# A change to a kernel

A Trainium2 kernel in raw Bass. Each change is traced through the code before it is run; then its result is given, and at the end why.

## The inputs

From the reference program:

~~~python
kernel_name = 'mk_flamingo_gated_d1_seqx_r8_a998d9'
~~~

The reference program's inputs, by name, type and shape:

~~~text
x: float32 [4, 256, 256]
ctx_1024: float32 [4, 256, 128]
g_xattn: float32 [1]
g_ffn: float32 [1]
L0_xattn_in_proj_w: float32 [256, 128]
L0_xattn_conv_w: float32 [256, 4]
L0_xattn_conv_b: float32 [256]
L0_xattn_x_proj_w: float32 [40, 256]
L0_xattn_dt_proj_w: float32 [256, 8]
L0_xattn_dt_proj_b: float32 [256]
L0_xattn_A_log: float32 [256, 16]
L0_xattn_D: float32 [256]
L0_ffn_gate_w: float32 [256, 8]
L0_ffn_w0: float32 [8, 256, 512]
L0_ffn_w1: float32 [8, 256, 512]
L0_ffn_wo: float32 [8, 512, 256]
L0_ffn_decoder_segment_ids: int32 [4, 256]
L0_ffn_decoder_positions: int32 [4, 256]
~~~

## The kernel

This version passes the check below. Parts that the changes do not touch are left out, as marked.

~~~python
from contextlib import ExitStack
import numpy as np
import concourse.bass as bass
from concourse import mybir
F32 = mybir.dt.float32
F32R = mybir.dt.float32r
I32 = mybir.dt.int32
U32 = mybir.dt.uint32
ALU = mybir.AluOpType
ACT = mybir.ActivationFunctionType
AX_X = mybir.AxisListType.X
P = 128
B, L, DX = 4, 256, 256
DM, DI, DS, DC, DR = 128, 256, 16, 4, 8
E, MH, TOPK = 8, 512, 2
TOK = B * L
NBLK = TOK // P
NQ = 2
QB = B // NQ
QT = QB * L
QBLK = QT // P
NT = NQ * DS * 2
# ... lines 23 to 26 left out
TURN_X_AT, X_OUT_AT, BASE_AT, BASE_OUT_AT = (25, 25, 46, 54), (30, 30, 51, 59), (31, 60, 61), 36
ADD_X_AT, ADD_GZ_AT, X2_OUT_AT = (37, 38), (39, 40), (44, 45)
ROUTER_AT, LOGITS_AT, STATS_AT, MEAN_AT = (47, 48), 53, (46, 47, 48, 49, 51), 57
# ... lines 30 to 43 stand in the diff
C_RING = 4
def build(nc, x, ctx_1024, g_xattn, g_ffn, in_proj_w, conv_w, conv_b, x_proj_w, dt_proj_w, dt_proj_b,
          A_log, D, gate_w, w0, w1, wo, out):
    stack = ExitStack()
    with stack:
        def sb(name, shape, dt=F32):
            return stack.enter_context(nc.sbuf_tensor(name, shape, dt))
        def sem(name):
            return stack.enter_context(nc.semaphore(name))
        at_W = -(-nc.sbuf_base // 32) * 32
        W0 = sb("W0", [P, E, 2, MH])
        W1 = sb("W1", [P, E, 2, MH])
        WO = sb("WO", [P, E, 4, DX])
        at_W0_hi = nc.sbuf_base
        early = sb("early", [P, E * 2 * MH])
        taken = [0]
        def early_part(n):
            taken[0] += n
            return early[:, taken[0] - n:taken[0]]
        ctx_sb = early_part(NBLK * DM).rearrange("p (t d) -> p t d", t=NBLK)
# ... lines 64 to 66 left out
        sp_relu, sp_ln, sp_rest = ([early_part(QT) for h in range(2)] for _ in range(3))
        flat = lambda t: t.rearrange("p a b -> p (a b)")
        for terms, buf in ((sp_relu, flat(ctx_sb)), (sp_ln, tapw.rearrange("p h k d -> p (h k d)")), (sp_rest, flat(ctxT))):
            terms += [buf[:, h * QT:(h + 1) * QT] for h in range(2)]
        inw = early_part(2 * DM).rearrange("p (h d) -> p h d", h=2)
        inwT = early_part(2 * P)
        assert taken[0] <= E * 2 * MH
        at_W1_hi = nc.sbuf_base
        free_W1 = sb("free_W1", [P, 6, 2, MH])
        BC = sb("BC", [P, NQ, QT], F32R)
        xT = sb("xT", [P, 2, QT])
        assert at_W1_hi - at_W0_hi == nc.sbuf_base - at_W1_hi == E * 2 * MH * 4
        in_WO = lambda n: WO[:, 2 * n:2 * n + 2, :, :]
        delta_sb, du_sb = (in_WO(n).rearrange("p e k n -> p (e k n)").rearrange("p (q h t) -> p q h t", q=NQ, h=2) for n in (0, 1))
        zs = in_WO(2).rearrange("p e k n -> p (e k n)").rearrange("p (t d) -> p t d", t=NBLK)
        C_rep = in_WO(3).rearrange("p e k n -> p (e k n)").rearrange("p (r t) -> p r t", r=C_RING)
        sel = sb("sel", [P, 2 * DS], F32R)
        at_dA = nc.sbuf_base
        dA = sb("dA", [P, 2, QT])
        at_states = nc.sbuf_base
        states = sb("states", [P, RING, QT])
        at_hC = nc.sbuf_base
        hC = sb("hC", [P, 2, QT])
        at_u = nc.sbuf_base
        u = sb("u", [P, NQ, 2, QT])
        xn = u[:, :, :, :].rearrange("p q h t -> p (q h t)").rearrange("p (t d) -> p t d", t=NBLK)
        at_xs = nc.sbuf_base
        xs = sb("xs", [P, NBLK, DX])
        x_cols = xs[:, :, :].rearrange("p t (d k) -> p t k d", k=2)
        z_cols = zs.rearrange("p t (l r) -> p t r l", r=2)
        ident = sb("ident", [P, P])
        ones = sb("ones", [P, P])
        scaled_id = sb("scaled_id", [P, P])
        before = sb("before", [P, P])
# ... lines 101 to 106 left out
        neg_id = sb("neg_id", [P, P])
# ... lines 108 to 117 left out
        lg = sb("lg", [P, QT])
        xproj_sb = lg[0:DR + 2 * DS, 0:DX]
        diag_D = lg[:, DX:2 * DX].rearrange("p (h e) -> p h e", h=2)
# ... lines 121 to 160 left out
        def overlay(name, shape, offset):
            return nc.alloc_sbuf_tensor_at(name, shape, F32R, offset=offset)
        x_tile = [hC[:, 0, i * DX:(i + 1) * DX] for i in range(2)]
        row_hot = overlay("row_hot", [P, NQ * TOPK * QBLK, P], at_states)
        slot_w = overlay("slot_w", [P, 2, NQ * TOPK * QBLK, COLS], at_dA)
# ... lines 166 to 177 stand in the diff
        PD = [stack.enter_context(nc.psum_tensor(f"PD{i}", [P, 512], F32)) for i in range(2)]
        PU = [stack.enter_context(nc.psum_tensor(f"PU{i}", [P, 512], F32)) for i in range(2)]
        PY = stack.enter_context(nc.psum_tensor("PY", [P, 2, QT], F32))
        PZ = [stack.enter_context(nc.psum_tensor(f"PZ{i}", [P, 512], F32)) for i in range(2)]
        bank = [PD[0][:, :], PD[1][:, :], PU[0][:, :], PU[1][:, :], PY[:, 0, :], PY[:, 1, :], PZ[0][:, :], PZ[1][:, :]]
        xprojT_ps = [bank[3][:, h * 64:h * 64 + DR + 2 * DS] for h in range(2)]
        dtwT_ps = [bank[3][0:DR, (h + 1) * P:(h + 2) * P] for h in range(2)]
        gate_sum = bank[3][:, 3 * P + 8:3 * P + 8 + E]
        dt_w_ps = bank[6]
        inwT_ps = bank[0][:, 0:2 * P]
        XI = {(0, 0): bank[0], (1, 0): bank[2], (1, 1): bank[5]}
        CONV = bank[1]
        DRAW = [bank[i] for i in (6, 7, 6, 7)]
        XD = [bank[i][0:BC_LO + 2 * DS, :] for i in (4, 7)]
        DEC, BCR = bank[0:2], bank[2:4]
# ... lines 193 to 199 stand in the diff
        tapw_ok, ctxT_ps, ctxT_ok, ctxT_act, tapT_ps, tapT_ok = map(sem, ("tapw_ok", "ctxT_ps", "ctxT_ok", "ctxT_act", "tapT_ps", "tapT_ok"))
        smallT_ps, small_ok, Aexp_ok, Aneg_ok, sel_ok = map(sem, ("smallT_ps", "small_ok", "Aexp_ok", "Aneg_ok", "sel_ok"))
        tanh_ok, stats_ok, ln_var, rstd_ok, nmr_ok, zs_ok = map(sem, ("tanh_ok", "stats_ok", "ln_var", "rstd_ok", "nmr_ok", "zs_ok"))
        inwT_ps_ok, inwT_ok, xi_ps = map(sem, ("inwT_ps_ok", "inwT_ok", "xi_ps"))
        taps_ok = {(q, h): sem(f"taps_ok{q}{h}") for q, h in ((0, 0), (1, 0), (1, 1))}
        conv_ps, u_ok, xd_ps, dt_ok, bc_hi, bc_lo, draw_ps, abs_ok, relu_ok, sp_exp_ok, sp_ln_ok, one_plus, rest_ok = map(
            sem, ("conv_ps", "u_ok", "xd_ps", "dt_ok", "bc_hi", "bc_lo", "draw_ps", "abs_ok", "relu_ok", "sp_exp_ok", "sp_ln_ok",
                  "one_plus", "rest_ok"))
        delta_ok, du_ok = sem("delta_ok"), sem("du_ok")
        delta_ps, delta_copied, du_pool = map(sem, ("delta_ps", "delta_copied", "du_pool"))
        dec_clear, b_ps, c_ps, c_ok = sem("dec_clear"), sem("b_ps"), sem("c_ps"), sem("c_ok")
        diag_ok, gz_ok, x2_ps, logits_ok = sem("diag_ok"), sem("gz_ok"), sem("x2_ps"), sem("logits_ok")
        exp_done, dbu_done, scan_done, hc_done, y_done = map(sem, ("exp_done", "dbu_done", "scan_done", "hc_done", "y_done"))
        row_i_ok = sem("row_i_ok")
        x_stored, row_hot_ok, slot_id_ok, table_ps, y_at_ok, x_at_ok = map(
            sem, ("x_stored", "row_hot_ok", "slot_id_ok", "table_ps", "y_at_ok", "x_at_ok"))
        x2_ok, stats2_ok, ln_var2, rstd2_ok, nmr2_ok, xn_ok, logit_ps = map(
            sem, ("x2_ok", "stats2_ok", "ln_var2", "rstd2_ok", "nmr2_ok", "xn_ok", "logit_ps"))
        gc_ok, xT_turned, xT_kept, base_ps, base_kept = map(
# ... lines 219 to 226 stand in the diff
        neg_ok = sem("neg_ok")
        eps_ok = sem("eps_ok")
        dtwT_ok, dt_w_made, dt_w_ok, first_tap, base_ok = map(sem, ("dtwT_ok", "dt_w_made", "dt_w_ok", "first_tap", "base_ok"))
        base_pool, relu_act = sem("base_pool"), sem("relu_act")
        x_in = [sem("x_in0"), sem("x_in1")]
        xT_ps, xT_ok, g_ps, u_ps, silu_ok, hid_ok, hidT_ps, hidT_ok, hidT_split, WO_ok, WO_split, y_ps, y_sb = map(
            sem, ("xT_ps", "xT_ok", "g_ps", "u_ps", "silu_ok", "hid_ok", "hidT_ps", "hidT_ok", "hidT_split", "WO_ok", "WO_split",
                  "y_ps", "y_sb"))
        y_out = [sem("y_out0"), sem("y_out1")]
        slot_hot_ok, wts_ok, slot_w_ok, w_at_ps, w_at_ok = map(sem, ("slot_hot_ok", "wts_ok", "slot_w_ok", "w_at_ps", "w_at_ok"))
        stored = sem("stored")
        block = stack.enter_context(nc.Block())
# ... lines 239 to 250 stand in the diff
            sp.dma_start(inw, in_proj_w.rearrange("(p h) d -> p h d", p=P)).then_inc(ld["inw"], 16)
            for q in range(NQ):
                sp.dma_start(xs[:, q * QBLK:(q + 1) * QBLK, :].rearrange("p (b r) d -> p b r d", r=2),
                             x[q * QB:(q + 1) * QB].rearrange("b (p r) d -> p b r d", p=P)).then_inc(ld[f"x{q}"], 16)
            sp.dma_start(gate_sb[:, :, :], gate_w.rearrange("(p k) e -> p k e", p=P)).then_inc(ld["gate"], 16)
            sp.dma_start(Aneg[:, :, :], A_log.rearrange("(p h) n -> p h n", p=P)).then_inc(ld["A"], 16)
            for i, gv in enumerate((g_xattn, g_ffn)):
                sp.dma_start(gates[:, i:i + 1], gv.rearrange("(a n) -> a n", a=1).to_broadcast((P, 1))).then_inc(ld["gates"], 16)
            sp.wait_ge(ld["small"], 16 * 2)
            sp.wait_ge(ld["cols"], 16 * 3)
            sp.wait_ge(ld["gate"], 16)
            sp.wait_ge(ld["x1"], 16)
            for e in range(E):
                sp.dma_start(W1[:, e, :, :], w1[e].rearrange("(k p) m -> p k m", p=P)).then_inc(ld["w1"], 16)
            for e in range(E):
                sp.dma_start(W0[:, e, :, :], w0[e].rearrange("(k p) m -> p k m", p=P)).then_inc(ld["w0"], 16)
            def store_rows(q):
                sp.wait_ge(xn_ok, QBLK * (q + 1))
                sp.dma_start(x_rows[q * QT:(q + 1) * QT, :].rearrange("(b p r) d -> p b r d", p=P, r=2),
                             xn[:, q * QBLK:(q + 1) * QBLK, :].rearrange("p (b r) d -> p b r d", r=2)).then_inc(x_stored, 16)
            def store_x2(q):
                sp.wait_ge(x2_ok, (q + 1) * QB)
                sp.dma_start(out[q * QT:(q + 1) * QT, :].rearrange("(b p r) d -> p b r d", p=P, r=2),
                             xs[:, q * QBLK:(q + 1) * QBLK, :].rearrange("p (b r) d -> p b r d", r=2)).then_inc(stored, 16)
            def load_WO(n):
                for e in range(2 * n, 2 * n + 2):
                    sp.dma_start(WO[:, e, :, :], wo[e].rearrange("(k p) n -> p k n", p=P)).then_inc(ld["wo"], 16)
            store_x2(0)
            sp.wait_ge(hc_done, NT - 1)
            sp.wait_ge(exp_done, NT)
            sp.wait_ge(dbu_done, NT)
            load_WO(0)
            load_WO(1)
            sp.wait_ge(last_hc, 1)
            load_WO(3)
            store_rows(0)
            sp.wait_ge(x2_ps, NQ * QB)
# ... lines 288 to 290 left out
            for i in range(2):
                sp.wait_ge(y_out[i], 16 * ((SLOTS + 1 - i) // 2))
        @block.gpsimd
        def _(pool):
            pool.memset(ident[:, :], 0.0).then_inc(consts, 1)
            pool.wait_ge(consts, 1)
            pool.affine_select(out=ident[:, :], in_=ident[:, :], compare_op=ALU.not_equal, fill=1.0, base=0,
# ... lines 298 to 300 left out
            pool.tensor_tensor(sel[:, :], ident[:, BC_HI:BC_HI + 2 * DS], ident[:, BC_LO:BC_LO + 2 * DS], ALU.add).then_inc(sel_ok, 1)
# ... lines 302 to 314 left out
            for q in range(NQ):
                pool.iota(result_id[:, q, :, :].rearrange("p k (b r) -> p k b r", r=2), pattern=[[0, TOPK], [L, QB], [1, 2]], base=q * QT + 1,
# ... lines 317 to 320 left out
            pool.memset(neg_id[:, :], 0.0).then_inc(neg_ok, 1)
            pool.wait_ge(neg_ok, 1)
            pool.affine_select(out=neg_id[:, :], in_=neg_id[:, :], compare_op=ALU.not_equal, fill=-1.0, base=0,
# ... lines 324 to 326 left out
            for h in range(2):
                pool.tensor_scalar(diag_D[:, h, :], ident[:, :], cols[:, 2, h:h + 1], None, ALU.mult).then_inc(diag_ok, 1)
            pool.wait_ge(relu_act, 1)
            pool.wait_ge(rest_ok, 2)
            pool.tensor_tensor(sp_relu[1], sp_relu[1], sp_rest[1], ALU.subtract).then_inc(base_pool, 1)
            def drive_input(c):
# ... lines 333 to 341 stand in the diff
                    pool.wait_ge(c_ok, pair + 1)
                    pool.wait_ge(scan_done, n + 1)
# ... lines 344 to 351 stand in the diff
                        pool.wait_ge(mean_neg, 1)
                        pool.tensor_scalar(nmr[:, 0:QBLK], nmr[:, 0:QBLK], -1.0, None, ALU.mult).then_inc(nmr2_pool, 1)
            times_C(0, DU_AT[0])
            drive_input(2)
# ... lines 356 to 363 stand in the diff
                if s >= 2:
                    pool.wait_ge(xT_ps, s - 1)
                pool.indirect_dma_start(out=x_tile[s % 2], out_offset=None, in_=x_rows,
# ... lines 367 to 371 left out
            for s in range(SLOTS):
# ... lines 373 to 377 left out
                pool.indirect_dma_start(out=out, out_offset=bass.IndirectOffsetOnAxis(ap=y_at[:, s:s + 1], axis=0),
                                        in_=y_tile[s % 2], in_offset=None, compute_op=ALU.add).then_inc(y_out[s % 2], 16)
        @block.scalar
        def _(act):
# ... lines 382 to 388 left out
            act.activation(inwT, inwT_ps, ACT.Copy).then_inc(inwT_ok, 1)
            act.wait_ge(ctxT_ps, 2 * QB * NQ)
            act.wait_ge(ctxT_ok, 1)
            act.activation(ctxT[:, QB:, DC - 1:].rearrange("p b (l r) -> p b r l", r=2),
                           bank[5].rearrange("p (b r l) -> p b r l", b=QB, r=2), ACT.Copy).then_inc(ctxT_act, 1)
            act.wait_ge(tapT_ps, 1)
            act.activation(tapwT[:, 1, :, :].rearrange("p k e -> p (k e)"), bank[7], ACT.Copy).then_inc(tapT_ok, 1)
            act.wait_ge(ld["convw"], 16)
            def start_taps(q, h):
                act.wait_ge(xi_ps, 2 * q + h - (1 if q else 0) + 1)
                act.activation(u[:, q, h, :], XI[q, h], ACT.Copy, scale=convw[:, h, DC - 1:DC]).then_inc(first_tap, 1)
            def root_first(q):
# ... lines 401 to 404 left out
                act.activation(rstd[:, 0, cut], std[:, 0, cut], ACT.Exp, scale=-0.5).then_inc(rstd_ok, 1)
            start_taps(0, 0)
            act.wait_ge(smallT_ps, 1)
            act.activation(dtwT[:, :, :].rearrange("r h e -> r (h e)"), bank[3][0:DR, P:3 * P], ACT.Copy).then_inc(dtwT_ok, 1)
# ... lines 409 to 413 left out
            act.activation(dt_w.rearrange("p h e -> p (h e)"), dt_w_ps, ACT.Copy).then_inc(dt_w_ok, 1)
            for h in range(2):
                src = xprojT_ps[h][:, DR:DR + 2 * DS].rearrange("p (o n) -> p o n", o=1).to_broadcast((P, 2, 2 * DS))
                act.activation(xprojT[:, h, BC_HI:].rearrange("p (r n) -> p r n", r=2), src, ACT.Copy).then_inc(small_ok, 1)
            def normed(blocks):
                act.wait_ge(nmr2_ok if blocks[0] else nmr2_pool, 1)
                for i in blocks:
                    act.activation(xn[:, i, :], xs[:, i, :], ACT.Identity, bias=nmr[:, i:i + 1],
                                   scale=rstd[:, 1, i:i + 1]).then_inc(xn_ok, 1)
            def x2_out(b):
                act.wait_ge(x2_ps, b + 1)
                act.activation(xs[:, 2 * b:2 * b + 2, :].rearrange("p t d -> p (t d)"), PZ[b % QB][:, :], ACT.Copy).then_inc(x2_ok, 1)
            def delta_out(c):
                act.wait_ge(delta_ps, c - 1)
                act.activation(delta[c], DRAW[c], ACT.Copy).then_inc(delta_copied, 1)
            def x_out(q, k):
                act.wait_ge(xT_turned, 2 * q + k + 1)
                if q:
                    act.wait_ge(base_ps, q)
                act.activation(xT[:, k, :], PZ[k][:, :], ACT.Copy).then_inc(xT_kept, 1)
            def base_out(q):
# ... lines 435 to 441 stand in the diff
                if c == 1:
                    act.wait_ge(conv_ps, 1)
# ... lines 444 to 446 left out
            def silu_z(i):
                act.activation(zs[:, i, :], xs[:, i, :], ACT.Silu, bias=nmr[:, i:i + 1],
                               scale=rstd[:, 0, i:i + 1]).then_inc(zs_ok, 1)
# ... lines 450 to 466 left out
            def plus_one(c):
                act.wait_ge(relu_act, c)
                act.wait_ge(sp_exp_ok, c + 1)
                act.activation(DRAW[c], sp_exp[c], ACT.Identity, bias=1.0).then_inc(one_plus, 1)
            def exponent(c):
                act.wait_ge(abs_ok, c + 1)
                act.activation(sp_exp[c], sp_exp[c], ACT.Exp, scale=-1.0).then_inc(sp_exp_ok, 1)
# ... lines 474 to 478 left out
            def rows_hi(q):
                act.wait_ge(xd_ps, q + 1)
                act.wait_ge(consts, 3)
                act.activation(BC[0:BC_LO + 2 * DS, q, :], XD[q], ACT.Copy).then_inc(bc_hi, 1)
            def decay(at, end):
                for n in range(at, end):
# ... lines 485 to 490 left out
                    if n in DELTA_AT:
                        delta_out(2 + DELTA_AT.index(n))
                    if n == ROOT_AT:
# ... lines 494 to 509 stand in the diff
                            act.wait_ge(hc_done, 2 * (pair - C_RING + 1))
                        act.activation(C_rep[:, pair % C_RING, :], BCR[(pair + 1) % 2], ACT.Copy).then_inc(c_ok, 1)
                    act.wait_ge(delta_copied if q else delta_ok, h + 1)
                    if n >= 2:
                        act.wait_ge(scan_done, n - 1)
                    act.activation(DEC[n % 2].rearrange("p (b l) -> p b l", b=QB)[:, :, 1:L],
                                   delta[2 * q + h].rearrange("p (b l) -> p b l", b=QB)[:, :, 1:L],
                                   ACT.Exp, scale=Aneg[:, h, pair % DS:pair % DS + 1]).then_inc(exp_done, 1)
            def root(q):
# ... lines 519 to 523 left out
                act.activation(rstd[:, 1, cut], std[:, 1, cut], ACT.Exp, scale=-0.5).then_inc(rstd2_ok, 1)
# ... lines 525 to 558 left out
            decay(16, NT)
            base_out(1)
            act.wait_ge(exp_done, NT)
            act.preload_act_table_set("silu_and_others")
            for i in (QBLK, QBLK + 2, QBLK + 1, QBLK + 3):
                silu_z(i)
            act.preload_act_table_set("natural_log_exp_and_others")
# ... lines 566 to 584 stand in the diff
            act.wait_ge(stored, 16 * NQ)
            def xT_out(s, i):
                act.wait_ge(xT_ps, s + 1)
# ... lines 588 to 593 stand in the diff
                    act.wait_ge(hidT_ps, s - 1)
                act.activation(hid[:, i, :], bank[i][:, :], ACT.Silu).then_inc(silu_ok, 1)
            def hidT_out(s, i):
# ... lines 597 to 599 left out
                act.activation(hidT_hi[:, :, :].rearrange("p k t -> p (k t)"), bank[4 + i], ACT.Copy).then_inc(hidT_ok, 1)
            def WO_out(s, i):
                expert = act.value_load(slot_tab[0:1, bass.ds(s, 1)], min_val=0, max_val=E - 1)
                if not (isinstance(s, int) and s < 2):
                    act.wait_ge(y_ps, s - 1)
                for h in range(2):
                    cut = slice(2 * h, 2 * h + 2)
                    act.activation(WO_hi[i][:, cut, :].rearrange("p k n -> p (k n)"),
                                   WO[:, bass.ds(expert, 1), cut, :].rearrange("p o k n -> p (o k n)"), ACT.Copy).then_inc(WO_ok, 1)
            def y_out_of_bank(s, i, reused):
# ... lines 610 to 612 left out
                act.activation(y_tile[i], bank[7][:, i * DX:(i + 1) * DX], ACT.Copy,
                               scale=w_at[:, bass.ds(s, 1)]).then_inc(y_sb, 1)
# ... lines 615 to 640 left out
        def _(pe):
            pe.wait_ge(consts, 2)
            for _ in range(8):
                pe.matmul(bank[3][:, 0:P], ident[:, :], ident[:, :], start=True, stop=True)
            pe.wait_ge(ld["ctx"], 16)
            for t in range(NBLK):
                pe.transpose(bank[4 + t // 4][:, (t % 4) * P:(t % 4 + 1) * P], ctx_sb[:, t, :], ident[:, :]).then_inc(ctxT_ps, 1)
            pe.wait_ge(ld["inw"], 16)
            for h in range(2):
                mm = pe.transpose(inwT_ps[:, h * P:(h + 1) * P], inw[:, h, :], ident[:, :])
            mm.then_inc(inwT_ps_ok, 1)
            pe.wait_ge(tapw_ok, DC)
            for k in range(DC):
                mm = pe.transpose(bank[7][:, k * P:(k + 1) * P], tapw[:, 1, k, :], ident[:, :])
# ... lines 655 to 664 left out
            for h in range(2):
                pe.transpose(dtwT_ps[h], dtw_sb[:, h, :], ident[:, :])
# ... lines 667 to 700 left out
            def spread_B(pair):
# ... lines 702 to 704 left out
                pe.matmul(BCR[pair % 2], sel[:, pair % DS:pair % DS + 1].to_broadcast((P, P)), BC[:, pair // DS, :], start=True, stop=True).then_inc(b_ps, 1)
            def spread_C(pair):
# ... lines 707 to 709 left out
                pe.matmul(BCR[(pair + 1) % 2], sel[:, DS + pair % DS:DS + pair % DS + 1].to_broadcast((P, P)), BC[:, pair // DS, :], start=True, stop=True).then_inc(c_ps, 1)
            def sum_states(n):
# ... lines 712 to 717 left out
                if n == NT - 1:
                    pe.wait_ge(last_hc, 1)
                else:
                    pe.wait_ge(hc_done, n + 1)
                pe.matmul(PY[:, h, :], ident[:, :], hC[:, n % 2, :], start=False, stop=(m == DS - 1)).then_inc(y_done, 1)
# ... lines 723 to 730 left out
            def delta_sum(c, part):
# ... lines 732 to 737 left out
                else:
                    pe.wait_ge(sp_ln_ok, c + 1)
                    pe.matmul(DRAW[c], ident[:, :], sp_ln[c], start=False, stop=True).then_inc(delta_ps, 1)
            def turn_x(q, k):
# ... lines 742 to 745 left out
                else:
                    pe.wait_ge(delta_copied, 2)
# ... lines 748 to 750 left out
            def base_logits(q, r):
# ... lines 752 to 755 left out
                if r == QBLK - 1:
                    mm.then_inc(base_ps, 1)
            def add_x(q, r):
# ... lines 759 to 762 left out
                for l in range(2):
                    pe.matmul(PZ[r][:, l * DX:(l + 1) * DX], ident[:, :], xs[:, q * QBLK + 2 * r + l, :], start=(l == 0), stop=False)
# ... lines 765 to 781 left out
            def ranks():
                pe.wait_ge(mask_ok, 1)
                pe.matmul(RANKS[:, 0:E * NBLK], before[:, :], mask[:, :, :].rearrange("p e t -> p (e t)"), start=True, stop=False)
                pe.wait_ge(mask_sum, 1)
                pe.matmul(COUNT[:, 0:E], ones[:, :], upto[:, :, NBLK - 1], start=True, stop=True).then_inc(count_ps, 1)
# ... lines 787 to 834 left out
                through(at, BASE_AT[1 + r // 2] + 1)
                base_logits(1, r)
                at = BASE_AT[1 + r // 2] + 1
# ... lines 838 to 850 stand in the diff
            for r in range(QB):
                add_gz(1, r)
            pe.wait_ge(dbu_done, NT)
            pe.wait_ge(c_ok, NT // 2)
            ranks()
# ... lines 856 to 865 stand in the diff
                if j % 4 == 0:
# ... lines 867 to 881 stand in the diff
                    pe.wait_ge(xT_split, s)
# ... lines 883 to 890 stand in the diff
                    mm = pe.matmul(dest[i][:, :], x[i][:, k, :], w[:, bass.ds(expert, 1), k, :].rearrange("p o m -> p (o m)"),
# ... lines 892 to 905 stand in the diff
                    pe.wait_ge(w_at_ok, 2)
                else:
                    pe.wait_ge(hidT_split, s - 1)
                for k in range(4):
                    mm = pe.transpose(bank[4 + i][:, k * P:(k + 1) * P], hid[:, i, k * P:(k + 1) * P], ident[:, :])
                mm.then_inc(hidT_ps, 1)
            def down(s, i):
# ... lines 913 to 916 left out
                for n, (x, w) in enumerate(((hidT_hi, WO_hi[i]), (hidT_hi, WO_lo[i]), (hidT_lo, WO_hi[i]))):
# ... lines 918 to 921 left out
                    for k in range(4):
                        mm = pe.matmul(bank[7][:, i * DX:(i + 1) * DX], x[:, k, :], w[:, k, :],
# ... lines 924 to 927 left out
            def step(s, i, loaded, turn=True, nxt=True):
# ... lines 929 to 932 left out
                hid_turn(s, i)
                if nxt:
# ... lines 935 to 951 stand in the diff
            with pe.Fori(0, (SLOTS - 5) // UNROLL) as t:
                for j in range(UNROLL):
# ... lines 954 to 962 left out
        def _(dve):
# ... lines 964 to 969 left out
            dve.tensor_copy(ctxT[:, 0:QB, DC - 1:].rearrange("p b (l r) -> p b r l", r=2),
                            bank[4].rearrange("p (b r l) -> p b r l", b=QB, r=2)).then_inc(ctxT_ok, 1)
            dve.memset(xprojT[:, :, 0:BC_HI], 0.0).then_inc(small_ok, 1)
            def first_stats(q):
# ... lines 974 to 982 left out
                dve.tensor_scalar(vare[:, 0, cut], mv[:, 0, cut, 1], EPS, None, ALU.add).then_inc(stats_ok, 1)
# ... lines 984 to 988 left out
            def taps(q, h):
# ... lines 990 to 992 left out
                for back in range(1, DC):
                    if back > 1:
                        dve.wait_ge(taps_ok[q, h], back - 1)
                    dve.scalar_tensor_tensor(out=q_u[:, :, back:], in0=xi[:, :, 0:L - back], scalar=convw[:, h, DC - 1 - back:DC - back],
                                             in1=q_u[:, :, back:], op0=ALU.mult, op1=ALU.add).then_inc(taps_ok[q, h], 1)
# ... lines 998 to 1002 left out
            def centred_gate():
                dve.wait_ge(smallT_ps, 2)
                dve.wait_ge(small_ok, 3)
                dve.scalar_tensor_tensor(out=gc[:, :, :], in0=gate_sum.rearrange("p (o e) -> p o e", o=1).to_broadcast((P, 2, E)), scalar=-1.0 / DX,
                                         in1=gate_sb[:, :, :], op0=ALU.mult, op1=ALU.add).then_inc(gc_ok, 1)
# ... lines 1008 to 1010 left out
                dve.tensor_scalar(scaled_id[:, :], ident[:, :], tg[:, 0:1], None, ALU.mult).then_inc(gc_ok, 1)
            def rows_lo(q):
                dve.wait_ge(bc_hi, q + 1)
                rows = slice(BC_LO, BC_LO + 2 * DS)
                dve.tensor_tensor(BC[rows, q, :], XD[q][rows, :], BC[rows, q, :], ALU.subtract).then_inc(bc_lo, 1)
            def relu(c):
                dve.wait_ge(abs_ok, c + 1)
                dve.tensor_scalar(sp_relu[c], DRAW[c], cols[:, 1, c % 2:c % 2 + 1], 0.0, ALU.add, ALU.max).then_inc(relu_ok, 1)
            def rounding(c):
                if c < 2:
                    dve.wait_ge(sp_exp_ok, c + 1)
                    dve.tensor_scalar(sp_rest[c], sp_exp[c], 1.0, None, ALU.add).then_inc(one_plus, 1)
                dve.wait_ge(one_plus, c + 1)
                dve.scalar_tensor_tensor(out=sp_rest[c], in0=sp_rest[c] if c < 2 else DRAW[c], scalar=1.0, in1=sp_exp[c],
                                         op0=ALU.subtract, op1=ALU.subtract).then_inc(rest_ok, 1)
            def delta_sum(c):
# ... lines 1027 to 1031 left out
                dve.tensor_tensor(delta[c], sp_relu[c], sp_ln[c], ALU.add).then_inc(delta_ok, 1)
# ... lines 1033 to 1041 left out
            dve.tensor_tensor(sp_relu[0], sp_relu[0], sp_rest[0], ALU.subtract).then_inc(base_ok, 1)
# ... lines 1043 to 1049 left out
            def drive(n):
                q, pair, h = n // (2 * DS), n // 2, n % 2
                dve.wait_ge(b_ps, pair + 1)
# ... lines 1053 to 1056 left out
            def scan(n):
                dve.wait_ge(exp_done, n + 1)
                dve.wait_ge(dbu_done, n + 1)
                dve.tensor_tensor_scan(states[:, n % RING, :], DEC[n % 2], states[:, n % RING, :], 0.0,
                                       ALU.mult, ALU.add).then_inc(scan_done, 1)
            def through(at, end):
                for n in range(at, end):
                    if n + 1 < NT:
                        drive(n + 1)
                    scan(n)
            def gated(q, h):
                it = 2 * q + h
                dve.wait_ge(y_done, NT // NQ * q + 2 * DS - 1 + h)
# ... lines 1070 to 1101 left out
            def logits_of(q):
                cut = slice(q * QBLK, (q + 1) * QBLK)
                dve.wait_ge(base_kept, q + 1)
                for h in range(2):
# ... lines 1106 to 1108 left out
                    dve.tensor_tensor(logits[:, cut, :].rearrange("p t e -> p (t e)"), LOGITS[q][h][:, h * 64:h * 64 + QBLK * E],
                                      (logits if h else base)[:, cut, :].rearrange("p t e -> p (t e)"), ALU.add).then_inc(logits_ok, 1)
# ... lines 1111 to 1118 left out
            def chosen_two(found):
# ... lines 1120 to 1122 left out
                    chosen = mark(dve.tensor_tensor(hot[:, :, k, :, :], which, topi[:, :, k:k + 1].rearrange("p (q t) o -> p q t o", q=NQ).to_broadcast((P, NQ, QBLK, E)), ALU.is_equal))
                need(chosen)
                dve.tensor_tensor(mask[:, :, :].rearrange("p e (q t) -> p q t e", q=NQ), hot[:, :, 0, :, :], hot[:, :, 1, :, :], ALU.add).then_inc(mask_ok, 1)
# ... lines 1126 to 1135 stand in the diff
                dve.wait_ge(row_i_ok, 1)
                dve.tensor_tensor(row_hot[:, 4 * j:4 * j + 4, :], ri, rf, ALU.is_equal).then_inc(row_hot_ok, 1)
            def places():
                n = NQ * TOPK * QBLK
                dve.wait_ge(count_ps, 1)
# ... lines 1141 to 1145 left out
                tiled = mark(dve.tensor_reduce(tiles[:, :], over[:, :, :], AX_X, ALU.add))
                row_stat(7)
                need(tiled)
                ends = mark(dve.tensor_tensor_scan(tile_end[:, :], ones[:, 0:E], tiles[:, :], 0.0, ALU.mult, ALU.add))
# ... lines 1150 to 1152 left out
                starts = mark(dve.tensor_tensor(first_slot[:, :], tile_end[:, :], tiles[:, :], ALU.subtract))
# ... lines 1154 to 1156 left out
                placed = mark(dve.scalar_tensor_tensor(out=rank[:, :, :].rearrange("p t e -> p e t"), in0=first_slot[:, :].rearrange("p (e o) -> p e o", o=1).to_broadcast((P, E, NBLK)),
                                                       scalar=float(P), in1=RANKS[:, 0:E * NBLK].rearrange("p (e t) -> p e t", e=E), op0=ALU.mult, op1=ALU.add))
# ... lines 1159 to 1165 left out
                summed = mark(dve.tensor_reduce(rank_f[:, :, :, :].rearrange("p q k t -> p (q k t)"), picked[:, :, :, :, :].rearrange("p q k t e -> p (q k t) e"), AX_X, ALU.add))
# ... lines 1167 to 1207 left out
            through(LOGITS_AT, NT)
            dve.wait_ge(c_ok, NT // 2)
            dve.wait_ge(y_done, NT - 2)
            dve.wait_ge(scan_done, NT)
            dve.tensor_tensor(hC[:, 1, :], states[:, (NT - 1) % RING, :], C_rep[:, (NT // 2 - 1) % C_RING, :], ALU.mult).then_inc(last_hc, 1)
# ... lines 1213 to 1217 left out
            link(dve.tensor_tensor(gap[:, :], top[:, :, 1], top[:, :, 0], ALU.subtract))
# ... lines 1219 to 1221 left out
            link(dve.tensor_scalar(eden[:, :], egap[:, :], 1.0, None, ALU.add))
# ... lines 1223 to 1227 left out
            dve.tensor_scalar(x_at[:, :], TABLE[:, 0:COLS], -1.0, 0.0, ALU.add, ALU.max).then_inc(x_at_ok, 1)
# ... lines 1229 to 1231 left out
            dve.tensor_tensor(w_lo[:, :], of_wts, w_hi[:, :], ALU.subtract).then_inc(w_lo_ok, 1)
# ... lines 1233 to 1240 left out
            expert = mark(dve.tensor_reduce(slot_f[:, :], ended[:, :, :], AX_X, ALU.add))
            empty = mark(dve.tensor_scalar(spare[:, :], TABLE[:, 0:COLS], 0.0, spare_id[:, 0:1], ALU.is_equal, ALU.mult))
            need(expert)
# ... lines 1244 to 1257 stand in the diff
                dve.tensor_tensor(hid[:, i, :], bank[2 + i][:, :], hid[:, i, :], ALU.mult).then_inc(hid_ok, 1)
            def split_hidT(s, i):
                dve.wait_ge(hidT_ok, s + 1)
                dve.tensor_tensor(hidT_lo[:, :, :].rearrange("p k t -> p (k t)"), bank[4 + i],
                                  hidT_hi[:, :, :].rearrange("p k t -> p (k t)"), ALU.subtract).then_inc(hidT_split, 1)
            def split_WO(s, i):
                expert = dve.value_load(slot_tab[0:1, bass.ds(s, 1)], min_val=0, max_val=E - 1)
                for h in range(2):
                    cut = slice(2 * h, 2 * h + 2)
                    dve.wait_ge(WO_ok, 2 * s + h + 1)
                    dve.tensor_tensor(WO_lo[i][:, cut, :].rearrange("p k n -> p (k n)"),
                                      WO[:, bass.ds(expert, 1), cut, :].rearrange("p o k n -> p (o k n)"),
                                      WO_hi[i][:, cut, :].rearrange("p k n -> p (k n)"), ALU.subtract).then_inc(WO_split, 1)
            split_x(0, 0)
            dve.wait_ge(w_at_ps, 1)
            dve.tensor_copy(w_at[:, :], bank[5][:, 0:COLS]).then_inc(w_at_ok, 1)
            dve.wait_ge(w_at_ok, 1)
            dve.tensor_tensor(w_at[:, :], w_at[:, :], bank[5][:, COLS:2 * COLS], ALU.add).then_inc(w_at_ok, 1)
# ... lines 1276 to 1294 left out
def kernel(**inputs):
# ... lines 1296 to 1303 left out
    out = nc.dram_tensor("out", (TOK + P, DX), F32, kind="ExternalOutput").ap()
    build(nc, *args, out)
    result = run_bass_kernel_spmd(nc, [arrays], core_ids=[0])
    return result.results[0]["out"][:TOK].reshape(B, L, DX)
~~~

## The check

Each version is built for the chip and then run in the instruction-level simulator with its race detector on. The run must end, and the outputs must be finite and agree with the reference within bounds. A version can fail by a data race, a semaphore race, a deadlock, NaN or inf, wrong values, a read of memory that it has not written, or a refusal by the build. The simulator fills memory that was never written with NaN and refuses most reads of bytes that still belong to an earlier tile.

## Change 1, to the kernel above

~~~diff
--- before.py
+++ after.py
@@ -30,14 +30,10 @@
 ADD_NEXT_AT = 62
 RAW_AT, LOW_AT, ROOT_AT = 4, 3, 54
 UNROLL = 6
-WARM = 1
 SPLITS = tuple((w, e, k) for w, experts in ((1, range(6)), (0, range(E)), (1, range(6, E))) for e in experts for k in range(2))
-SPLIT_AT = (3, 6, 9, 12, 15, 18, 24, 26, 31, 33, 36, 39, 41, 44, 47, 49, 52, 54)
-EARLY = len(SPLIT_AT)
-UPPER_AT = (50, 53, 56, 57, 59, 60, 62)
-POOL_SPLITS = tuple(range(EARLY, EARLY + 4))
-PE_SPLITS = tuple(range(EARLY + 6, EARLY + 10))
-DVE_SPLITS = tuple(range(EARLY + 4, EARLY + 6)) + tuple(range(EARLY + 10, len(SPLITS)))
+UPPER_AT = (3, 6, 9, 12, 15, 18, 21, 23, 26, 28, 31, 33, 36, 38, 40, 42, 43, 46, 48, 49, 51, 52, 54, 56, 57, 59, 60, 62)
+LOWER_AT = (14, 25, 35, 44, 51, 58)
+SPINS = (4, 1, 2)
 COLS = SLOTS + SLOTS % 2
 BC_HI, BC_LO = 32, 64
 RING = 4
@@ -166,12 +162,13 @@
         w_hi, w_lo = (overlay(name, [P, NQ * TOPK * QBLK], at_dA + (6 + i) * 512) for i, name in enumerate(("w_hi", "w_lo")))
         slot_id = overlay("slot_id", [P, NQ * TOPK * QBLK, COLS], at_hC + 2 * DX * 4)
         xT_hi_t = overlay("xT_hi", [P, 2, 2, P], at_states + QT * 4)
-        xT_lo_t = overlay("xT_lo", [P, 2, 2, P], at_states)
+        xT_neglo_t = overlay("xT_neglo", [P, 2, 2, P], at_states)
         hidT_hi, hidT_lo = (overlay(n, [P, 4, P], at_states + b * QT * 4) for n, b in (("hidT_hi", 2), ("hidT_lo", 3)))
         WO_hi, WO_lo = ([overlay(f"{n}{i}", [P, 4, DX], at + b * 4 * DX * 4) for i, at in enumerate((at_u, at_xs))]
                         for n, b in (("WO_hi", 0), ("WO_lo", 1)))
-        xT_hi, xT_lo = ([t[:, i, :, :] for i in range(2)] for t in (xT_hi_t, xT_lo_t))
-        W0_hi, W1_hi = overlay("W0_hi", [P, E, 2, MH], at_W0_hi), overlay("W1_hi", [P, E, 2, MH], at_W1_hi)
+        xT_neg_t = overlay("xT_neg", [P, 2, 2, P], at_hC + QT * 4)
+        xT_hi, xT_neg, xT_neglo = ([t[:, i, :, :] for i in range(2)] for t in (xT_hi_t, xT_neg_t, xT_neglo_t))
+        W0_neg, W1_neg = overlay("W0_neg", [P, E, 2, MH], at_W0_hi), overlay("W1_neg", [P, E, 2, MH], at_W1_hi)
         W0_lo, W1_lo = overlay("W0_lo", [P, E, 2, MH], at_W), overlay("W1_lo", [P, E, 2, MH], at_W + E * 2 * MH * 4)
         y_tile = [lg[:, i * DX:(i + 1) * DX] for i in range(2)]
         dt_w = xT[:, 0, :].rearrange("p (h e) -> p h e", h=2)
@@ -193,7 +190,6 @@
         LOGITS, RANKS = ((bank[7], bank[7]), (bank[0], bank[1])), bank[2]
         COUNT = bank[5]
         TABLE = bank[3]
-        SPLIT = [bank[i] for i in (4, 0, 1, 7)]
         x_rows = nc.dram_tensor("x_rows", [TOK, DX], F32, kind="Internal").ap()
         ld = {n: sem("ld_" + n) for n in ("ctx", "inw", "convw", "small", "cols", "gate", "A", "x0", "x1", "gates", "w0", "w1", "wo")}
         consts = sem("consts")
@@ -219,8 +215,9 @@
             sem, ("gc_ok", "xT_turned", "xT_kept", "base_ps", "base_kept"))
         route, mask_ok, rank_ps, egap_ok, slots_ok = map(
             sem, ("route", "mask_ok", "rank_ps", "egap_ok", "slots_ok"))
-        W_hi_ok, W_lo_pool, W_lo_dve, xT_split = map(sem, ("W_hi_ok", "W_lo_pool", "W_lo_dve", "xT_split"))
-        W_lo_ps, W_lo_act, last_hc, mask_sum, count_ps = map(sem, ("W_lo_ps", "W_lo_act", "last_hc", "mask_sum", "count_ps"))
+        W_neg_ok, xT_split, xT_neg_ok = map(sem, ("W_neg_ok", "xT_split", "xT_neg_ok"))
+        W_lo_in = [sem("W0_lo_in"), sem("W1_lo_in")]
+        last_hc, mask_sum, count_ps = map(sem, ("last_hc", "mask_sum", "count_ps"))
         w_hi_ok, w_lo_ok = sem("w_hi_ok"), sem("w_lo_ok")
         gap_ok = sem("gap_ok")
         nmr2_pool, mean_neg = sem("nmr2_pool"), sem("mean_neg")
@@ -239,12 +236,9 @@
         def whole_part(i):
             w, e, k = SPLITS[i]
             return (W0, W1)[w][:, e, k, :]
-        def hi_part(i):
+        def neg_part(i):
             w, e, k = SPLITS[i]
-            return (W0_hi, W1_hi)[w][:, e, k, :]
-        def lo_part(i):
-            w, e, k = SPLITS[i]
-            return (W0_lo, W1_lo)[w][:, e, k, :]
+            return (W0_neg, W1_neg)[w][:, e, k, :]
         @block.sync
         def _(sp):
             sp.dma_start(ctx_sb.rearrange("p (b r) d -> p b r d", r=2), ctx_1024.rearrange("b (p r) d -> p b r d", p=P)).then_inc(ld["ctx"], 16)
@@ -333,9 +327,11 @@
                 pool.wait_ge(delta_copied, c - 1)
                 pool.wait_ge(u_ok, 2 * NQ)
                 pool.tensor_tensor(du[c], delta[c], u[:, c // 2, c % 2, :], ALU.mult).then_inc(du_pool, 1)
-            def lower(i):
-                pool.wait_ge(W_hi_ok, i + 1)
-                pool.tensor_tensor(lo_part(i), whole_part(i), hi_part(i), ALU.subtract).then_inc(W_lo_pool, 1)
+            def lower(g):
+                w, e, _ = SPLITS[4 * g]
+                pool.wait_ge(W_neg_ok, 4 * (g + 1))
+                pool.dma_start((W0_lo, W1_lo)[w][:, e:e + 2, :, :], (W0_neg, W1_neg)[w][:, e:e + 2, :, :].bitcast(F32),
+                               accum_op=ALU.add).then_inc(W_lo_in[w], 16)
             def times_C(at, end):
                 for n in range(at, end):
                     pair = n // 2
@@ -344,8 +340,8 @@
                     if n >= 2:
                         pool.wait_ge(y_done, n - 1)
                     pool.tensor_tensor(hC[:, n % 2, :], states[:, n % RING, :], C_rep[:, pair % C_RING, :], ALU.mult).then_inc(hc_done, 1)
-                    if n in SPLIT_AT:
-                        lower(SPLIT_AT.index(n))
+                    if n in LOWER_AT:
+                        lower(LOWER_AT.index(n))
                     if n == MEAN_AT:
                         pool.wait_ge(rstd2_ok, 1)
                         pool.tensor_tensor(nmr[:, 0:QBLK], mv[:, 1, 0:QBLK, 0], rstd[:, 1, 0:QBLK], ALU.mult).then_inc(mean_neg, 1)
@@ -356,8 +352,8 @@
             times_C(DU_AT[0], DU_AT[1])
             drive_input(3)
             times_C(DU_AT[1], NT - 1)
-            for i in POOL_SPLITS:
-                lower(i)
+            for g in range(len(LOWER_AT), len(SPLITS) // 4):
+                lower(g)
             pool.wait_ge(x_stored, 16 * NQ)
             pool.wait_ge(x_at_ok, 1)
             def x_gather(s):
@@ -435,7 +431,7 @@
                 act.wait_ge(base_ps, q + 1)
                 act.activation(base[:, q * QBLK:(q + 1) * QBLK, :].rearrange("p t e -> p (t e)"), PZ[0][:, 0:QBLK * E], ACT.Copy).then_inc(base_kept, 1)
             def upper(i):
-                act.activation(hi_part(i), whole_part(i), ACT.Copy).then_inc(W_hi_ok, 1)
+                act.activation(neg_part(i), whole_part(i), ACT.Copy, scale=-1.0).then_inc(W_neg_ok, 1)
             def silu_u(c):
                 q, h = divmod(c, 2)
                 act.wait_ge(ld["cols"], 16 * 3)
@@ -494,16 +490,15 @@
                         root(0)
                     if n in X2_OUT_AT:
                         x2_out(X2_OUT_AT.index(n))
-                    if n in SPLIT_AT:
-                        if n == SPLIT_AT[0]:
+                    if n in UPPER_AT:
+                        i = UPPER_AT.index(n)
+                        if i == 0:
                             act.wait_ge(ld["w1"], 16 * E)
-                        if SPLITS[SPLIT_AT.index(n)] == (0, 0, 0):
+                        if SPLITS[i] == (0, 0, 0):
                             act.wait_ge(ld["w0"], 16 * E)
                             act.wait_ge(delta_copied, 2)
                             act.wait_ge(one_plus, 2 * NQ)
-                        upper(SPLIT_AT.index(n))
-                    if n in UPPER_AT:
-                        upper(EARLY + UPPER_AT.index(n))
+                        upper(i)
                     if h == 0:
                         act.wait_ge(c_ps, pair + 1)
                         if pair >= C_RING:
@@ -566,19 +561,16 @@
             act.wait_ge(b_ps, NT // 2)
             act.wait_ge(c_ps, NT // 2)
             normed(range(QBLK))
-            for i in range(EARLY + len(UPPER_AT), EARLY + 9):
+            for i in range(len(UPPER_AT), len(UPPER_AT) + 2):
                 upper(i)
             x2_out(2)
             x2_out(3)
-            for i in range(EARLY + 9, len(SPLITS)):
+            for i in range(len(UPPER_AT) + 2, len(SPLITS)):
                 upper(i)
             root(1)
             normed(range(QBLK, NBLK))
             act.wait_ge(gap_ok, 1)
             act.activation(egap[:, :], gap[:, :], ACT.Exp).then_inc(egap_ok, 1)
-            for j in range(len(PE_SPLITS)):
-                act.wait_ge(W_lo_ps, j + 1)
-                act.activation(lo_part(PE_SPLITS[j]), SPLIT[j], ACT.Copy).then_inc(W_lo_act, 1)
             act.preload_act_table_set("silu_and_others")
             act.wait_ge(ld["wo"], 16 * E)
             act.wait_ge(x_stored, 16 * NQ)
@@ -588,6 +580,9 @@
                 if not (isinstance(s, int) and s < 2):
                     act.wait_ge(u_ps, s - 1)
                 act.activation(xT_hi[i].rearrange("p k t -> p (k t)"), bank[6][:, i * DX:(i + 1) * DX], ACT.Copy).then_inc(xT_ok, 1)
+                act.wait_ge(xT_ok, s + 1)
+                act.activation(xT_neg[i].rearrange("p k t -> p (k t)"), xT_hi[i].bitcast(F32).rearrange("p k t -> p (k t)"), ACT.Copy,
+                               scale=-1.0).then_inc(xT_neg_ok, 1)
             def silu(s, i):
                 act.wait_ge(g_ps, s + 1)
                 if not (isinstance(s, int) and s < 2):
@@ -838,13 +833,11 @@
             through(at, ADD_NEXT_AT + 1)
             add_x(1, 1)
             through(ADD_NEXT_AT + 1, NT)
-            def low_part(j):
-                i = PE_SPLITS[j]
-                pe.wait_ge(W_hi_ok, i + 1)
-                pe.matmul(SPLIT[j], ident[:, :], whole_part(i), start=True, stop=False)
-                pe.matmul(SPLIT[j], neg_id[:, :], hi_part(i).bitcast(F32), start=False, stop=True).then_inc(W_lo_ps, 1)
+            def spin(times):
+                for _ in range(times):
+                    pe.matmul(PD[1][:, :], ident[:, :], W1_neg[:, 0, 0, :].bitcast(F32), start=True, stop=True)
             pe.wait_ge(scan_done, NT)
-            pe.wait_ge(W_hi_ok, 1)
+            pe.wait_ge(W_neg_ok, 1)
             router(1, 0)
             router(1, 1)
             add_x(1, 0)
@@ -856,10 +849,7 @@
             pe.wait_ge(neg_ok, 2)
             pe.wait_ge(gz_ok, 2 * NQ)
             pe.wait_ge(logits_ok, 2 * NQ)
-            for j in range(3):
-                low_part(j)
-            for _ in range(WARM):
-                pe.matmul(TABLE, ident[:, :], W1_hi[:, 0, 0, :].bitcast(F32), start=True, stop=True)
+            spin(SPINS[0])
             pe.wait_ge(slot_id_ok, 1)
             n = NQ * TOPK * QBLK
             for j in range(n):
@@ -867,15 +857,11 @@
                     pe.wait_ge(row_hot_ok, j // 4 + 1)
                 mm = pe.matmul(TABLE[:, 0:COLS], row_hot[:, j, :], slot_id[:, j, :], start=(j == 0), stop=(j == n - 1))
             mm.then_inc(table_ps, 1)
-            low_part(3)
+            spin(SPINS[1])
             pe.wait_ge(slot_w_ok, 2)
             for j in range(n):
                 mm = pe.matmul(bank[5][:, 0:2 * COLS].rearrange("p (i s) -> p i s", i=2), row_hot[:, j, :], slot_w[:, :, j, :], start=(j == 0), stop=(j == n - 1))
             mm.then_inc(w_at_ps, 1)
-            def keep_busy(times):
-                pe.wait_ge(W_lo_act, len(PE_SPLITS))
-                for _ in range(times):
-                    pe.matmul(PD[1][:, :], ident[:, :], W1_hi[:, 0, 0, :].bitcast(F32), start=True, stop=True)
             def x_turn(s, i, loaded):
                 pe.wait_ge(x_in[i], loaded)
                 if not (isinstance(s, int) and s < 1):
@@ -883,8 +869,8 @@
                 for k in range(2):
                     mm = pe.transpose(bank[6][:, i * DX + k * P:i * DX + (k + 1) * P], x_tile[i][:, k * P:(k + 1) * P], ident[:, :])
                 mm.then_inc(xT_ps, 1)
-            def product(hi, lo, dest, i, expert, done, split=None):
-                terms = [(x, w, k) for x, w in ((xT_hi, hi), (xT_hi, lo), (xT_lo, hi)) for k in range(2)]
+            def product(neg, lo, dest, i, expert, done, split=None):
+                terms = [(x, w, k) for x, w in ((xT_neg, neg), (xT_hi, lo), (xT_neglo, neg)) for k in range(2)]
                 for n, (x, w, k) in enumerate(terms):
                     if split is not None and n == 4:
                         pe.wait_ge(xT_split, split)
@@ -892,14 +878,14 @@
                                    start=(n == 0), stop=(n == len(terms) - 1))
                 mm.then_inc(done, 1)
             def gate(s, i, expert):
-                pe.wait_ge(xT_ok, s + 1)
+                pe.wait_ge(xT_neg_ok, s + 1)
                 if not (isinstance(s, int) and s < 2):
                     pe.wait_ge(silu_ok, s - 1)
-                product(W0_hi, W0_lo, bank[0:2], i, expert, g_ps, split=s + 1)
+                product(W0_neg, W0_lo, bank[0:2], i, expert, g_ps, split=s + 1)
             def up(s, i, expert):
                 if not (isinstance(s, int) and s < 2):
                     pe.wait_ge(hid_ok, s - 1)
-                product(W1_hi, W1_lo, bank[2:4], i, expert, u_ps)
+                product(W1_neg, W1_lo, bank[2:4], i, expert, u_ps)
             def hid_turn(s, i):
                 pe.wait_ge(hid_ok, s + 1)
                 if isinstance(s, int) and s < 2:
@@ -935,17 +921,15 @@
                     gate(s + 1, 1 - i, follows)
                     up(s + 1, 1 - i, follows)
                 down(s, i)
-            keep_busy(1)
+            spin(SPINS[2] // 2)
             x_turn(0, 0, 16)
-            keep_busy(1)
+            spin(SPINS[2] - SPINS[2] // 2)
             pe.wait_ge(slots_ok, 1)
             first = expert_of(0)
-            pe.wait_ge(W_lo_pool, EARLY + len(POOL_SPLITS))
-            pe.wait_ge(W_lo_act, len(PE_SPLITS))
-            pe.wait_ge(W_lo_dve, 2)
+            pe.wait_ge(W_lo_in[0], 16 * E // 2)
             gate(0, 0, first)
             x_turn(1, 1, 16)
-            pe.wait_ge(W_lo_dve, len(DVE_SPLITS))
+            pe.wait_ge(W_lo_in[1], 16 * E // 2)
             up(0, 0, first)
             step(0, 0, 32)
             step(1, 1, 32)
@@ -1126,10 +1110,6 @@
                 dve.wait_ge(mask_ok, 1)
                 dve.tensor_tensor_scan(upto[:, :, :].rearrange("p e t -> p (e t)"), carry[:, :, :].rearrange("p e t -> p (e t)"),
                                        mask[:, :, :].rearrange("p e t -> p (e t)"), 0.0, ALU.mult, ALU.add).then_inc(mask_sum, 1)
-            def lower(parts):
-                for i in parts:
-                    dve.wait_ge(W_hi_ok, i + 1)
-                    dve.tensor_tensor(lo_part(i), whole_part(i), hi_part(i), ALU.subtract).then_inc(W_lo_dve, 1)
             def rows_hot(j):
                 rf = row_i[:, :, :, :].rearrange("p q k t -> p (q k t)")[:, 4 * j:4 * j + 4].rearrange("p (n o) -> p n o", o=1).to_broadcast((P, 4, P))
                 ri = iota_row[:, :].rearrange("p (o r) -> p o r", o=1).to_broadcast((P, 4, P))
@@ -1244,14 +1224,12 @@
             expert = mark(dve.tensor_scalar(slot_f[:, :], slot_f[:, :], float(E - 1), None, ALU.min))
             need(expert)
             dve.tensor_copy(slot_tab[:, :], slot_f[:, :]).then_inc(slots_ok, 1)
-            lower(DVE_SPLITS[:2])
             dve.scalar_tensor_tensor(out=y_at[:, :], in0=TABLE[:, 0:COLS], scalar=-1.0, in1=spare[:, :],
                                      op0=ALU.add, op1=ALU.add).then_inc(y_at_ok, 1)
-            lower(DVE_SPLITS[2:])
             def split_x(s, i):
                 dve.wait_ge(xT_ok, s + 1)
-                dve.tensor_tensor(xT_lo[i].rearrange("p k t -> p (k t)"), bank[6][:, i * DX:(i + 1) * DX],
-                                  xT_hi[i].rearrange("p k t -> p (k t)"), ALU.subtract).then_inc(xT_split, 1)
+                dve.tensor_tensor(xT_neglo[i].rearrange("p k t -> p (k t)"), xT_hi[i].rearrange("p k t -> p (k t)"),
+                                  bank[6][:, i * DX:(i + 1) * DX], ALU.subtract).then_inc(xT_split, 1)
             def hidden(s, i):
                 dve.wait_ge(silu_ok, s + 1)
                 dve.wait_ge(u_ps, s + 1)
~~~

### Trace

1. Hunks in order.
 - Constants: `UPPER_AT` grows to 28 entries. `LOWER_AT` has 6 entries and `SPINS` is (4, 1, 2). The three split tuples go.
 - Overlays: `xT_lo` becomes `xT_neglo` at `at_states`, `xT_neg` is added at `at_hC + QT * 4`, and `W0_hi/W1_hi` become `W0_neg/W1_neg` at the same addresses.
 - PSUM: the `SPLIT` banks 4, 0, 1, 7 go.
 - Semaphores: `W_neg_ok`, `xT_neg_ok` and `W_lo_in[0..1]` come in; `W_hi_ok`, `W_lo_pool`, `W_lo_dve`, `W_lo_ps` and `W_lo_act` go.
 - Pool: `lower(g)` becomes an accumulating DMA into `W0_lo/W1_lo`.
 - Scalar: `upper` copies with scale -1, the schedule moves, the PSUM copies go, and `xT_neg` is written.
 - PE: `spin` replaces `low_part` and `keep_busy`, and the products and waits change.
 - Vector: `lower` goes and `split_x` swaps its operands.

2. Algebra. `neg` is -Wh. The DMA adds it to the bytes at `at_W`. `W0` is 8·2·512·4 = 32768 bytes, and `W1_lo` sits at `at_W + E * 2 * MH * 4`, so each `lo` lies exactly on its whole weight and becomes W - Wh. `xT_neglo` is Xh - X = -Xl. The terms `(xT_neg, neg)`, `(xT_hi, lo)`, `(xT_neglo, neg)` give XhWh + XhWl + XlWh. The signs close.

3. Groups. `SPLITS` holds w1 experts 0-5 (indices 0-11), w0 0-7 (12-27) and w1 6-7 (28-31). `lower(0)` starts at (1,0), `lower(2)` at (1,4), `lower(3)` at (0,0), `lower(6)` at (0,6), `lower(7)` at (1,6). Each covers `e:e + 2`, which is four parts, and waits for `4 * (g + 1)`. Each w gets four DMAs, 64 increments, equal to `16 * E // 2`. PE waits only for the full totals, so a partial DMA count cannot satisfy it.

4. Are the accumulating DMAs legal and ordered? The Trainium skill's DMA page ties accumulation and casts to GpSimd, and this one is issued there; its float32 source and F32R destination make a cast there too. Both sides are [128, 2, 2, 512], 2048 elements per partition. That page warns that an accumulate must not overlap another access of its bytes. The loads finish before `act.wait_ge(ld["w1"], 16 * E)` and the w0 wait. `upper` reads the whole parts before `W_neg_ok` rises, the DMA waits on that count, and groups are disjoint. The old PE and Vector readers of the whole weights are removed. The bytes were written by the loads, so the destination is not unwritten memory. Whether the builder accepts cast and accumulate in one transfer is not settled by a printed line; nothing printed refuses it.

5. Can Pool and Scalar block each other? `UPPER_AT[3]`=12 against `LOWER_AT[0]`=14; 23 against 25; 33 against 35; 42 against 44; 49 against 51; 56 against 58. Scalar at n=56, pair 28, needs `hc_done` 2·25 = 50. Pool reaches 50 before it stops at n=51 for count 20, which Scalar met at n=49. There is no cycle. After the loop, Pool waits for 28, then 32. Scalar's parts 30 and 31 follow `x2_out(3)`, which needs PE's `add_gz` work. The printed Pool inputs to it are finished by then, since `times_C(DU_AT[1], NT - 1)` comes first and the last state product is Vector's.

6. `W0_neg` overwrites `early` from n=36 instead of 41. Could `act.wait_ge(delta_copied, 2)` wait on Scalar's own later `delta_out`? `DELTA_AT` is not printed. However, Scalar at n=33 (q=1, h=1) already executes `act.wait_ge(delta_copied if q else delta_ok, h + 1)` with value 2, so both copies precede 36. These imply that PE finished reading the `early` softplus terms for c=2,3. The `delta_ok` waits at n=0 and 1 cover c=0,1. `one_plus` 4 is kept.

7. Parts 28 and 29 are `W1_neg` expert 6. `free_W1` holds six experts, so expert 6 lies on `BC` (4096 bytes) and expert 7 on `xT`. Now 28 and 29 run before `x2_out(2)`. The waits `b_ps, NT // 2` and `c_ps, NT // 2` precede them, and all `BC` matmuls are then complete. Parts 30 and 31 still follow `x2_out(3)`, behind PE's `router` calls. No early overwrite.

8. `xT_neg` is 2·2·128·4 = 2048 bytes, exactly `hC[:, 1, :]`; `x_tile` uses `hC[:, 0, :]`. `slot_id` is at `at_hC + 2 * DX * 4`, also +2048. Is it still live? PE's table matmuls read it, and `slot_w` is awaited by `pe.wait_ge(slot_w_ok, 2)`. The w_at matmuls and `x_turn(0, 0, 16)` come later on PE, and matmuls complete in program order by the Trainium skill's TensorE page. `xT_out` waits `xT_ps`, so `xT_neg` is written after all of that. What builds `slot_w` is left out, but its completion is in that chain.

9. Reuse in the slot loop. For s=0, `xT_hi` raises `xT_ok` to 1, Scalar waits 1, then writes `xT_neg` and raises `xT_neg_ok` to 1. `gate(0)` waits 1. For s=2, Scalar waits `u_ps` 1, the end of `up(0)`, the last reader of half 0. Middle s=10: `u_ps` 9, the end of `up(8)`. The last slot has the same form. `xT_ok` has only Scalar increments. The second activation reads SBUF only, so it does not meet Vector's bank 6 read in `split_x`.

10. `spin` writes bank 1. Its latest prior users are DEC, closed by `scan_done, NT`, and LOGITS for q=1,h=1, closed by `pe.wait_ge(logits_ok, 2 * NQ)` (four increments). RANKS is bank 2 and COUNT bank 5. `W1_neg[:, 0, 0, :]` is part 0, covered by `W_neg_ok` 1. Only PE touches bank 1 until `gate(1)`.

11. What did the removed waits order besides the weights? `keep_busy` waited for `W_lo_act`, which put Scalar's `x2_out(2)` read of bank 6 before `x_turn(0)`. Now `x_turn(0)` waits `x_in[0]`; the gather waits `x_stored, 16 * NQ`, which needs `xn_ok` 8, from `normed` after `x2_out`. Closed.

12. `W_lo_dve` also came after Vector's `y_at` read of TABLE, bank 3, which happens after `slots_ok`. `up(1)` writes bank 3. Could it now overtake that read? `gate(0)` waits `xT_split` 1 before term 4, and `split_x(0, 0)` is after `y_at` on Vector, a strict FIFO engine whose start of one operation follows the drain of the previous. `hid_turn(0)` also waits `hid_ok` 1. `up(1)` is later than both on PE, so the order survives. `up(0)` writes bank 2, whose RANKS readers precede `slots_ok`.

13. Operands. `xT_neglo` has one SBUF and one PSUM input on Vector, legal. Copy with an immediate scale and F32R output is an ordinary ACTIVATE. Net semaphores fall by one, and SBUF use does not grow.

14. Weighing. No fault was found in ordering, counts or algebra. The riskiest new access is the in-place accumulating DMA; `pool.wait_ge(W_neg_ok, 4 * (g + 1))` and the two `W_lo_in` waits close its order. The remaining doubt is acceptance of an F32R accumulate by the build. The forecast is a pass.

Verdict before the run: it passes the check (chance of passing: 80 in 100).

### Result

The version read memory that it had not written, or went out of bounds.

~~~text
RuntimeError: Attempt to read data for sbuf tensor W1_lo_66 (id: 95) accessed memory that's potentially conflicting with
  - W1 (line 46, 
~~~

## Trying a fix

The message, cut after `W1 (line 46, `, refuses a read through `W1_lo_66` of bytes that belong to `W1`. Step 4 judged those bytes written by the loads, but they were written under another tensor's name. `lower(0)` issues the first accumulate, on `W1_lo[:, 0:2]`. With `accum_op=ALU.add` a DMA reads its destination, and nothing has been written through `W1_lo` yet. The old `lower` only wrote `lo_part(i)` and read `whole_part(i)`, so it never met this. The accumulating `pool.dma_start` set it off; `W0_lo` has the same slip. One tensor must serve load, accumulate and product. Renaming only the DMA's destination would leave PE reading `W1_lo` over `W1`. Making `W0` and `W1` F32R tensors, with F32 views for loads and `whole_part`, keeps the DMA's types and F32R products.

~~~diff
--- before.py
+++ after.py
@@ -48,6 +48,6 @@
             return stack.enter_context(nc.semaphore(name))
         at_W = -(-nc.sbuf_base // 32) * 32
-        W0 = sb("W0", [P, E, 2, MH])
-        W1 = sb("W1", [P, E, 2, MH])
+        W0 = sb("W0", [P, E, 2, MH], F32R)
+        W1 = sb("W1", [P, E, 2, MH], F32R)
         WO = sb("WO", [P, E, 4, DX])
         at_W0_hi = nc.sbuf_base
@@ -170,5 +170,5 @@
         xT_hi, xT_neg, xT_neglo = ([t[:, i, :, :] for i in range(2)] for t in (xT_hi_t, xT_neg_t, xT_neglo_t))
         W0_neg, W1_neg = overlay("W0_neg", [P, E, 2, MH], at_W0_hi), overlay("W1_neg", [P, E, 2, MH], at_W1_hi)
-        W0_lo, W1_lo = overlay("W0_lo", [P, E, 2, MH], at_W), overlay("W1_lo", [P, E, 2, MH], at_W + E * 2 * MH * 4)
+        W0_lo, W1_lo = W0, W1
         y_tile = [lg[:, i * DX:(i + 1) * DX] for i in range(2)]
         dt_w = xT[:, 0, :].rearrange("p (h e) -> p h e", h=2)
@@ -236,5 +236,5 @@
         def whole_part(i):
             w, e, k = SPLITS[i]
-            return (W0, W1)[w][:, e, k, :]
+            return (W0, W1)[w][:, e, k, :].bitcast(F32)
         def neg_part(i):
             w, e, k = SPLITS[i]
@@ -256,7 +256,7 @@
             sp.wait_ge(ld["x1"], 16)
             for e in range(E):
-                sp.dma_start(W1[:, e, :, :], w1[e].rearrange("(k p) m -> p k m", p=P)).then_inc(ld["w1"], 16)
+                sp.dma_start(W1[:, e, :, :].bitcast(F32), w1[e].rearrange("(k p) m -> p k m", p=P)).then_inc(ld["w1"], 16)
             for e in range(E):
-                sp.dma_start(W0[:, e, :, :], w0[e].rearrange("(k p) m -> p k m", p=P)).then_inc(ld["w0"], 16)
+                sp.dma_start(W0[:, e, :, :].bitcast(F32), w0[e].rearrange("(k p) m -> p k m", p=P)).then_inc(ld["w0"], 16)
             def store_rows(q):
                 sp.wait_ge(xn_ok, QBLK * (q + 1))
~~~

Load, negated copy, accumulate and product now name the same `W0` or `W1`, so no read crosses to another tensor. Sizes, addresses and counts stand. The F32 views keep the SP loads free of a cast, and the accumulate keeps the types it had when the failing version reached the simulator. The risks are a build rule on F32R operands whose tensor was first loaded as F32, a left-out use of `W0` or `W1`, and a later fault hidden by this one. A pass is likelier. Chance of passing: 72 in 100.

The patched version passed the check.

The run confirms that one name per region satisfies the check; it was not run on a chip. By printed addresses and types, the program does the same as before, so only the naming is mended. It tested `W0` and `W1` together. Two wordings go too far: the old `lower` also read `hi_part(i)`, and "must" is too strong, since a plain write through `W1_lo` before the accumulate could also supply ownership.

## Why change 1 failed

The deciding rule is the check's: it "refuses most reads of bytes that still belong to an earlier tile". Before the change, complete writes of `lo_part(i)` gave the overlay its own bytes before PE read them.

By address, the failing version would have added -Wh to the loaded W, behind the `W_neg_ok` wait, so this is likely a checker-only objection. How a chip rounds an F32R accumulate was not tested.

The trace in hindsight. Step 4 went wrong: "The bytes were written by the loads, so the destination is not unwritten memory." It tested whether the bytes were written, not under which tensor name. Step 2 had already found that "each `lo` lies exactly on its whole weight". Together with the deleted `lo_part(i)` writes, that showed the refusal before the run.

Step 14 picked the right access but closed only its order, and put its doubt on the build. The failing version reached the simulator, and the patched version passed with the same accumulate types.

Step 12 also overstates the Vector engine: the Trainium skill's VectorE page adds that a next op that is not held starts earlier, so "follows the drain" is not general. That did not affect this result. The recounted schedule numbers in steps 3, 5 and 6 hold.

To carry over. When an overwriting write into an overlay becomes an accumulating DMA, treat the destination as a read and ask under which tensor's name those bytes were last written. For most reads, correct bytes left by an aliased tensor do not satisfy this check.
